# A change to a kernel

A Trainium2 kernel in Tile for eight cores. Each change is traced through the code before it is run; then its result is given, and at the end why.

## The inputs

From the reference program:

~~~python
kernel_name = 'mk_seq_preln_d1_jaxref_r8_8a84ef'
~~~

The reference program's inputs, by name, type and shape, before any split over the cores:

~~~text
L0_attn_x: bfloat16 [8, 512, 128]
L0_attn_W_qkv: bfloat16 [384, 128]
L0_attn_b_qkv: bfloat16 [384]
L0_attn_W_proj: bfloat16 [128, 128]
L0_attn_b_proj: bfloat16 [128]
L0_ffn_Wg: bfloat16 [128, 8]
L0_ffn_alpha: bfloat16 [8]
L0_ffn_ln_w: bfloat16 [8, 128]
L0_ffn_ln_b: bfloat16 [8, 128]
L0_ffn_fc1_w: bfloat16 [8, 128, 512]
L0_ffn_fc1_b: bfloat16 [8, 512]
L0_ffn_fc2_w: bfloat16 [8, 512, 128]
L0_ffn_fc2_b: bfloat16 [8, 128]
~~~

## The kernel

This version passes the check below.

~~~python
from concourse import mybir, bass
F32 = mybir.dt.float32
BF = mybir.dt.bfloat16
ALU = mybir.AluOpType
ACTF = mybir.ActivationFunctionType
ENG = mybir.EngineType
EPS = 1e-5
RLO, RHI = 1e-36, 1e25
Q = 32
def input_shard_spec():
    return {"L0_attn_x": (("core_a", "core_b", "hbm"), None, None)}
def kernel(tc, ins, outs):
    nc = tc.nc
    out = outs[0]
    x_d = ins["L0_attn_x"]
    with (
        tc.sbuf_pool(name="const", bufs=1) as cp,
        tc.sbuf_pool(name="work", bufs=2) as wp,
        tc.sbuf_pool(name="pp", bufs=8) as ppool,
        tc.psum_pool(name="ps", bufs=2) as ps,
        tc.manual_schedule(engines={ENG.PE, ENG.Activation, ENG.DVE, ENG.Pool, ENG.SP}),
    ):
        x_sb = cp.tile([128, 4, 128], BF, name="x_sb")
        xv = x_d[0, :, :].rearrange("(i p) c -> p i c", p=128)
        wq_nat = cp.tile([128, 3, 128], BF, name="wq_nat")
        bqk = cp.tile([128, 3], BF, name="bqk")
        wp_nat = cp.tile([128, 128], BF, name="wp_nat")
        bv_b = cp.tile([128, 128], BF, name="bv_b")
        bp_b = cp.tile([128, 128], BF, name="bp_b")
        al_b = cp.tile([128, 8], BF, name="al_b")
        lnw = cp.tile([128, 8], BF, name="lnw")
        lnb = cp.tile([128, 8], BF, name="lnb")
        wg_sb = cp.tile([128, 8], BF, name="wg_sb")
        fc1n = cp.tile([128, 8, 512], BF, name="fc1n")
        fcb = [cp.tile([128, 512], BF, name=f"fcb{z}") for z in range(3)]
        fc2w = cp.tile([128, 8, 4, 128], BF, name="fc2w")
        fc2b = cp.tile([128, 128], BF, name="fc2b")
        cbp = [cp.tile([128, 128], BF, name=f"cbp{z}") for z in range(4)]
        dum = cp.tile([128, 512], BF, name="dum")
        nc.vector.memset(dum[:], 0.0)
        def load_fcb(e):
            nc.sync.dma_start(out=fcb[e % 3][127:128, :], in_=ins["L0_ffn_fc1_b"][e : e + 1, :])
        for z in range(3):
            nc.vector.memset(fcb[z][:], 0.0)
        with nc.allow_non_contiguous_dma(reason="small vectors"):
            nc.sync.dma_start(out=x_sb[:, 0:2, :], in_=xv[:, 0:2, :])
            nc.scalar.dma_start(
                out=wq_nat[:],
                in_=ins["L0_attn_W_qkv"][:, :].rearrange("(a p) c -> p a c", p=128),
            )
            nc.sync.dma_start(out=x_sb[:, 2:4, :], in_=xv[:, 2:4, :])
            nc.scalar.dma_start(
                out=bqk[:], in_=ins["L0_attn_b_qkv"][:].rearrange("(a p) -> p a", p=128)
            )
            nc.sync.dma_start(
                out=bv_b[:],
                in_=ins["L0_attn_b_qkv"][256:384].unsqueeze(0).broadcast_to([128, 128]),
            )
            nc.sync.dma_start(out=lnw[:], in_=ins["L0_ffn_ln_w"][:, :].rearrange("e c -> c e"))
            nc.sync.dma_start(out=lnb[:], in_=ins["L0_ffn_ln_b"][:, :].rearrange("e c -> c e"))
            nc.sync.dma_start(out=wp_nat[:], in_=ins["L0_attn_W_proj"][:, :])
            nc.sync.dma_start(
                out=bp_b[:], in_=ins["L0_attn_b_proj"][:].unsqueeze(0).broadcast_to([128, 128])
            )
            nc.sync.dma_start(out=wg_sb[:], in_=ins["L0_ffn_Wg"][:, :])
            for z in range(3):
                load_fcb(z)
            for h in range(2):
                nc.sync.dma_start(
                    out=fc1n[:, 4 * h : 4 * h + 4, :],
                    in_=ins["L0_ffn_fc1_w"][4 * h : 4 * h + 4, :, :].rearrange("e c f -> c e f"),
                )
            nc.sync.dma_start(
                out=al_b[:], in_=ins["L0_ffn_alpha"][:].unsqueeze(0).broadcast_to([128, 8])
            )
            for h in range(4):
                nc.sync.dma_start(
                    out=fc2w[:, 2 * h : 2 * h + 2, :, :],
                    in_=ins["L0_ffn_fc2_w"][2 * h : 2 * h + 2, :, :].rearrange(
                        "e (j p) h -> p e j h", p=128
                    ),
                )
        nc.scalar.preload_act_table(ACTF.Exp)
        ident = cp.tile([128, 128], BF, name="ident")
        nc.gpsimd.memset(ident[:], 0.0)
        nc.gpsimd.affine_select(
            out=ident[:], in_=ident[:], compare_op=ALU.not_equal, fill=1.0, base=0,
            pattern=[[-1, 128]], channel_multiplier=1,
        )
        m8c = cp.tile([128, 8, 2], BF, name="m8c")
        nc.gpsimd.memset(m8c[:], 1.0)
        nc.gpsimd.affine_select(
            out=m8c[:], in_=m8c[:], compare_op=ALU.is_ge, fill=0.0, base=0,
            pattern=[[-8, 8], [-64, 2]], channel_multiplier=1,
        )
        nc.gpsimd.affine_select(
            out=m8c[:], in_=m8c[:], compare_op=ALU.is_ge, fill=0.0, base=7,
            pattern=[[8, 8], [64, 2]], channel_multiplier=-1,
        )
        nhalf = cp.tile([128, 4], F32, name="nhalf")
        nc.gpsimd.memset(nhalf[:], -0.5)
        m8s = cp.tile([128, 8], F32, name="m8s")
        nc.vector.reduce_sum(m8s[:], m8c[:], axis=mybir.AxisListType.X)
        m8 = cp.tile([128, 8, 128], BF, name="m8")
        nc.vector.tensor_copy(m8[:], m8s[:].unsqueeze(2).broadcast_to([128, 8, 128]))
        ffn_on = []
        def misc(shape, dt, nm):
            if ffn_on and nm in ("cT_ps", "fb_ps"):
                return ps.tile(shape, dt, name=nm, tag="o", bufs=1)
            return ps.tile(shape, dt, name=nm, tag="m", bufs=3)
        o_t = {}
        cur = [0, False]
        def new_o(i):
            o_t[i] = ps.tile([128, 512], F32, name="o_ps", tag="o", bufs=1)
            cur[0] = i
        def warm(n, cols=368):
            for _ in range(n):
                nc.tensor.matmul(
                    o_t[cur[0]][:, 144 : 144 + cols], dum[:, 0:128], dum[:, 0:cols],
                    start=not cur[1], stop=not cur[1], skip_group_check=True,
                )
        wT = cp.tile([128, 3, 128], BF, name="wT")
        pT = cp.tile([128, 128], BF, name="pT")
        xnT = cp.tile([128, 4, 128], BF, name="xnT")
        kT = cp.tile([128, 4, 128], BF, name="kT")
        qm = cp.tile([128, 4, 8, 128], BF, name="qm")
        vx = cp.tile([128, 4, 16, 9], BF, name="vx")
        xb = cp.tile([128, 4, 128], F32, name="xb")
        st1 = cp.tile([128, 4, 6], F32, name="st1")
        mv1 = cp.tile([128, 4, 2], F32, name="mv1")
        ve1 = cp.tile([128, 4], F32, name="ve1")
        rs1 = cp.tile([128, 4], F32, name="rs1")
        xn_t, xT_t, qk_t, v_t, qT_t = {}, {}, {}, {}, {}
        def w_transposes():
            wT_ps = misc([128, 3, 128], BF, "wT_ps")
            for a in range(3):
                nc.tensor.transpose(wT_ps[:, a, :], wq_nat[:, a, :], ident[:])
            nc.scalar.copy(wT[:], wT_ps[:])
        def stats_a(i, n=1):
            for k in range(i, i + n):
                nc.vector.bn_stats(st1[:, k, :], x_sb[:, k, :])
        def stats_b(i, n=1):
            stats_c(i, n)
            stats_d(i, n)
            stats_e(i, n)
        def stats_c(i, n=1):
            for k in range(i, i + n):
                nc.vector.bn_aggr(mv1[:, k, :], st1[:, k, :])
        def stats_d(i, n=1):
            nc.vector.tensor_scalar_add(ve1[:, i : i + n], mv1[:, i : i + n, 1], EPS)
        def stats_e(i, n=1):
            nc.gpsimd.tensor_tensor(
                out=rs1[:, i : i + n], in0=ve1[:, i : i + n], in1=nhalf[:, 0:n], op=ALU.pow
            )
        def f_xn(i):
            xn = wp.tile([128, 128], BF, name="xn")
            nc.vector.tensor_scalar(
                out=xn[:], in0=x_sb[:, i, :], scalar1=mv1[:, i, 0:1], scalar2=rs1[:, i : i + 1],
                op0=ALU.subtract, op1=ALU.mult,
            )
            xn_t[i] = xn
        def f_T(i):
            xT_ps = misc([128, 128], BF, "xT_ps")
            nc.tensor.transpose(xT_ps[:], xn_t[i][:], ident[:])
            xT_t[i] = xT_ps
        def f_Tc(i, eng=None):
            if eng is nc.scalar:
                nc.scalar.copy(xnT[:, i, :], xT_t[i][:])
            else:
                nc.vector.tensor_copy(xnT[:, i, :], xT_t[i][:])
        def f_qk(i):
            q_ps = misc([128, 128], F32, "q_ps")
            nc.tensor.matmul(q_ps[:], wT[:, 0, :], xnT[:, i, :])
            k_ps = misc([128, 128], F32, "k_ps")
            nc.tensor.matmul(k_ps[:], wT[:, 1, :], xnT[:, i, :])
            qk_t[i] = (q_ps, k_ps)
        def f_v(i):
            v_ps = misc([128, 128], F32, "v_ps")
            nc.tensor.matmul(v_ps[:], xnT[:, i, :], wT[:, 2, :])
            v_t[i] = v_ps
        def f_kc(i, eng=None):
            if eng is nc.scalar:
                nc.scalar.activation(kT[:, i, :], qk_t[i][1][:], ACTF.Identity, bias=bqk[:, 1:2])
            else:
                nc.vector.tensor_scalar(
                    out=kT[:, i, :], in0=qk_t[i][1][:], scalar1=bqk[:, 1:2], scalar2=None,
                    op0=ALU.add,
                )
        def f_qc(i):
            qT = wp.tile([128, 128], BF, name="qT")
            nc.vector.tensor_scalar(
                out=qT[:], in0=qk_t[i][0][:], scalar1=bqk[:, 0:1], scalar2=None, op0=ALU.add,
            )
            qT_t[i] = qT
        def f_qm(i, a):
            nc.vector.tensor_tensor(
                out=qm[:, i, 4 * a : 4 * a + 4, :],
                in0=qT_t[i][:].unsqueeze(1).broadcast_to([128, 4, 128]),
                in1=m8[:, 4 * a : 4 * a + 4, :], op=ALU.mult,
            )
        def f_vc(i):
            nc.vector.tensor_tensor(
                out=vx[:, i, :, 0:8], in0=v_t[i][:].rearrange("p (h d) -> p h d", h=16),
                in1=bv_b[:].rearrange("p (h d) -> p h d", h=16), op=ALU.add,
            )
        d0 = cp.tile([128, 128], BF, name="d0")
        me = cp.tile([128, 8, 128], BF, name="me")
        iota8 = cp.tile([128, 8], F32, name="iota8")
        wgp = cp.tile([128, 8], BF, name="wgp")
        w1 = cp.tile([128, 8, 512], BF, name="w1")
        def prep_pad():
            nc.gpsimd.memset(ones[:], 1.0)
            nc.gpsimd.memset(fc2b[:], 0.0)
            for z in range(4):
                nc.gpsimd.memset(cbp[z][:], 0.0)
        def prep_pool():
            nc.gpsimd.affine_select(
                out=d0[:], in_=ident[:], compare_op=ALU.is_gt, fill=-1.0, base=127,
                pattern=[[0, 128]], channel_multiplier=-1,
            )
            nc.gpsimd.memset(d0[:, 127:128], 0.0)
            nc.gpsimd.iota(
                iota8[:], pattern=[[1, 8]], base=0, channel_multiplier=0,
                allow_small_or_imprecise_dtypes=True,
            )
        def load_fc2b():
            nc.sync.dma_start(out=fc2b[0:8, :], in_=ins["L0_ffn_fc2_b"][:, :])
        def prep_me(e, n):
            nc.gpsimd.tensor_tensor(
                out=me[:, e : e + n, :], in0=d0[:].unsqueeze(1).broadcast_to([128, n, 128]),
                in1=lnw[:, e : e + n].unsqueeze(2).broadcast_to([128, n, 128]), op=ALU.mult,
            )
            nc.gpsimd.tensor_copy(me[:, e : e + n, 127:128], lnb[:, e : e + n].unsqueeze(2))
        def prep_xb(i):
            nc.gpsimd.tensor_tensor(out=xb[:, i, :], in0=x_sb[:, i, :], in1=bp_b[:], op=ALU.add)
        s_small, w1_t = {}, {}
        def small_pe():
            pT_ps = misc([128, 128], BF, "pT_ps")
            nc.tensor.transpose(pT_ps[:], wp_nat[:], ident[:])
            wgp_ps = misc([128, 8], F32, "wgp_ps")
            nc.tensor.matmul(wgp_ps[:], d0[:], wg_sb[:])
            s_small[0] = (pT_ps, wgp_ps)
        def small_dve():
            pT_ps, wgp_ps = s_small[0]
            nc.vector.tensor_copy(pT[:], pT_ps[:])
            nc.vector.tensor_copy(wgp[:], wgp_ps[:])
        def prep_pe(e):
            w1_ps = misc([128, 512], F32, "w1_ps")
            nc.tensor.matmul(w1_ps[:], me[:, e, :], fc1n[:, e, :])
            w1_t[e] = w1_ps
        def prep_dve(e):
            nc.vector.tensor_tensor(
                out=w1[:, e, :], in0=w1_t[e][:], in1=fcb[e % 3][:], op=ALU.add,
            )
            if e + 3 < 8:
                load_fcb(e + 3)
        hT = cp.tile([128, 4, 128], BF, name="hT")
        acc = cp.tile([128, 4, 128], F32, name="acc")
        comb = cp.tile([128, 4, 8], F32, name="comb")
        PAIRS = []
        for i in range(4):
            PAIRS.append((i, i))
            PAIRS += [(i, j) for j in range(i)]
        NP = len(PAIRS)
        s_t, p_t = {}, {}
        pv_n = [0] * 4
        def qk(k):
            p, a = divmod(k, 2)
            i, j = PAIRS[p]
            s_ps = ps.tile([128, 2, 4, 128], F32, name="s_ps", tag="s", bufs=2)
            for g in range(2):
                nc.tensor.matmul(
                    s_ps[:, g, :, :], kT[64 * g : 64 * g + 64, j, :],
                    qm[64 * g : 64 * g + 64, i, 4 * a : 4 * a + 4, :],
                    tile_position=(64 * g, 0),
                )
            s_t[p, a] = s_ps
        def ex(k):
            p, a = divmod(k, 2)
            i, j = PAIRS[p]
            p_sb = ppool.tile([128, 8, 128], BF, name="p_sb")
            nc.scalar.activation(
                p_sb[:], s_t.pop((p, a))[:].rearrange("p a b t -> p (a b) t"), ACTF.Exp,
                scale=8 ** -0.5,
            )
            if i == j:
                nc.gpsimd.affine_select(
                    out=p_sb[:], in_=p_sb[:], compare_op=ALU.is_ge, fill=0.0, base=0,
                    pattern=[[0, 8], [1, 128]], channel_multiplier=-1,
                )
            p_t[p, a] = p_sb
        def pv(k):
            p, a = divmod(k, 2)
            i, j = PAIRS[p]
            done = pv_n[i]
            pv_n[i] += 1
            if done == 0 and i > 0:
                new_o(i)
            cur[1] = True
            p_sb = p_t.pop((p, a))
            for n in range(8):
                h = (n // 4) * 8 + a * 4 + n % 4
                nc.tensor.matmul(
                    o_t[i][:, 9 * h : 9 * h + 9], p_sb[:, n, :], vx[:, j, h, :],
                    start=(done == 0 and n == 0), stop=(done == 2 * i + 1 and n == 7),
                    skip_group_check=True,
                )
        on_t, oT_t, oTs_t, pr_t, x1_t, mv_t, ab_t, rr_t, h_t, hT_t = ({} for _ in range(10))
        lg_t, c_t, cb_t, cTp_t, cT_t, fb_t, th_t = ({} for _ in range(7))
        chk = cp.tile([128, 4, 17], F32, name="chk")
        ones = cp.tile([128, Q], BF, name="ones")
        rd_t, st_t, dl_t, ix_t = {}, {}, {}, {}
        def o_view(i):
            return o_t[i][:, 0:144].rearrange("p (h d) -> p h d", h=16)
        def rden(i):
            rd_t[i] = chk[:, i, 0:16]
            nc.vector.reciprocal(rd_t[i], o_view(i)[:, :, 8])
        def on_dve(i):
            on_t[i] = wp.tile([128, 16, 8], BF, name="on")
            nc.vector.tensor_tensor(
                out=on_t[i][:], in0=o_view(i)[:, :, 0:8],
                in1=rd_t[i].unsqueeze(2).broadcast_to([128, 16, 8]), op=ALU.mult,
            )
        def oT_pe(i):
            oT_t[i] = misc([128, 128], BF, "oT_ps")
            nc.tensor.transpose(oT_t[i][:], on_t[i][:].rearrange("p h d -> p (h d)"), ident[:])
        def oT_dve(i):
            oTs_t[i] = wp.tile([128, 128], BF, name="oT")
            nc.vector.tensor_copy(oTs_t[i][:], oT_t[i][:])
        def pr_pe(i):
            pr_t[i] = misc([128, 128], F32, "pr_ps")
            nc.tensor.matmul(pr_t[i][:], oTs_t[i][:], pT[:])
        def x1a(i):
            x1_t[i] = wp.tile([128, 128], F32, name="x1", bufs=4)
            nc.vector.tensor_tensor(out=x1_t[i][:], in0=pr_t[i][:], in1=xb[:, i, :], op=ALU.add)
        def x1b(i):
            st_t[i] = wp.tile([128, 6], F32, name="st")
            nc.vector.bn_stats(st_t[i][:], x1_t[i][:])
        def x1c(i):
            mv_t[i] = wp.tile([128, 2], F32, name="mv", bufs=4)
            nc.vector.bn_aggr(mv_t[i][:], st_t[i][:])
        def rr_pool(i):
            ab = wp.tile([128, 2], F32, name="ab", bufs=4)
            nc.gpsimd.tensor_scalar(
                out=ab[:, 0:1], in0=mv_t[i][:, 1:2], scalar1=1.0 + EPS, scalar2=EPS * EPS,
                op0=ALU.mult, op1=ALU.add,
            )
            nc.gpsimd.tensor_scalar_add(ab[:, 1:2], mv_t[i][:, 1:2], EPS)
            ab_t[i] = ab
            rr_t[i] = wp.tile([128, 2], F32, name="rr", bufs=4)
            nc.gpsimd.tensor_tensor(out=rr_t[i][:], in0=ab[:], in1=nhalf[:, 0:2], op=ALU.pow)
        def h_dve(i):
            h_sb = wp.tile([128, 128], BF, name="h_sb")
            nc.vector.tensor_scalar(
                out=h_sb[:], in0=x1_t[i][:], scalar1=mv_t[i][:, 0:1], scalar2=rr_t[i][:, 0:1],
                op0=ALU.subtract, op1=ALU.mult,
            )
            nc.vector.memset(h_sb[:, 127:128], 1.0)
            h_t[i] = h_sb
        def hT_pe(i):
            hT_t[i] = misc([128, 128], BF, "hT_ps")
            nc.tensor.transpose(hT_t[i][:], h_t[i][:], ident[:])
        def hT_dve(i):
            nc.vector.tensor_copy(hT[:, i, :], hT_t[i][:])
        def lg_pe(i):
            lg_t[i] = misc([128, 8], F32, "lg_ps")
            nc.tensor.matmul(lg_t[i][:], hT[:, i, :], wgp[:])
        rat_t = {}
        def rat_pool(i):
            rr = rr_t[i]
            rat_t[i] = wp.tile([128, 1], F32, name="rat", bufs=4)
            nc.gpsimd.tensor_scalar(
                out=rat_t[i][:], in0=rr[:, 1:2], scalar1=rr[:, 0:1], scalar2=ab_t[i][:, 0:1],
                op0=ALU.mult, op1=ALU.mult,
            )
        def chk_pool(i):
            nc.gpsimd.tensor_copy(chk[:, i, 16:17], mv_t[i][:, 1:2])
        chk_b = cp.tile([128, 68], BF, name="chk_b")
        flag = cp.tile([Q, 1], F32, name="flag")
        flags = cp.tile([Q, 8, 1], F32, name="flags")
        bad_i = cp.tile([Q, 1], mybir.dt.int32, name="bad_i")
        chk_t = {}
        def chk_all_pool():
            cl = cp.tile([128, 68], F32, name="cl")
            cv = chk[:].rearrange("p i c -> p (i c)")
            nc.gpsimd.tensor_scalar(
                out=cl[:], in0=cv, scalar1=RLO, scalar2=RHI, op0=ALU.max, op1=ALU.min
            )
            chk_t[1] = (cl, cv)
        def chk_eq_dve():
            cl, cv = chk_t[1]
            nc.vector.tensor_tensor(out=chk_b[:], in0=cl[:], in1=cv, op=ALU.is_equal)
        def chk_pe():
            chk_t[0] = misc([Q, 68], F32, "fb_ps")
            nc.tensor.matmul(chk_t[0][:], ones[:], chk_b[:])
        def chk_dve():
            cnt = cp.tile([Q, 1], F32, name="cnt")
            nc.vector.reduce_sum(cnt[:], chk_t[0][:], axis=mybir.AxisListType.X)
            nc.vector.tensor_scalar(
                out=flag[:], in0=cnt[:], scalar1=128 * 68 - 0.5, scalar2=None, op0=ALU.is_lt
            )
        def bad_dve():
            nc.vector.reduce_max(bad_i[:], flags[:, :, 0], axis=mybir.AxisListType.X)
        def gate_dve(i):
            m8v = wp.tile([128, 8], F32, name="m8v")
            nc.vector.max(m8v[:], lg_t[i][:])
            ix_t[i] = wp.tile([128, 8], mybir.dt.uint32, name="ix", bufs=4)
            nc.vector.max_index(ix_t[i][:], m8v[:], lg_t[i][:])
            dl_t[i] = wp.tile([128, 1], F32, name="dl", bufs=4)
            nc.vector.scalar_tensor_tensor(
                out=dl_t[i][:], in0=m8v[:, 0:1], scalar=m8v[:, 1:2], in1=rat_t[i][:],
                op0=ALU.subtract, op1=ALU.mult,
            )
        def comb_a(i):
            th = wp.tile([128, 1], F32, name="th")
            nc.scalar.activation(th[:], dl_t[i][:], ACTF.Tanh, scale=0.5)
            th_t[i] = th
        def comb_p(i):
            th = th_t[i]
            ixf = wp.tile([128, 2], F32, name="ixf")
            nc.gpsimd.tensor_copy(ixf[:], ix_t[i][:, 0:2])
            ww = wp.tile([128, 2], F32, name="ww")
            nc.gpsimd.tensor_scalar(
                out=ww[:, 0:1], in0=th[:], scalar1=0.5, scalar2=0.5, op0=ALU.mult, op1=ALU.add
            )
            nc.gpsimd.tensor_scalar(
                out=ww[:, 1:2], in0=th[:], scalar1=-0.5, scalar2=0.5, op0=ALU.mult, op1=ALU.add
            )
            c1 = wp.tile([128, 8], F32, name="c1")
            c2 = wp.tile([128, 8], F32, name="c2")
            nc.gpsimd.tensor_scalar(
                out=c1[:], in0=iota8[:], scalar1=ixf[:, 0:1], scalar2=ww[:, 0:1],
                op0=ALU.is_equal, op1=ALU.mult,
            )
            nc.gpsimd.tensor_scalar(
                out=c2[:], in0=iota8[:], scalar1=ixf[:, 1:2], scalar2=ww[:, 1:2],
                op0=ALU.is_equal, op1=ALU.mult,
            )
            nc.gpsimd.tensor_tensor(out=c1[:], in0=c1[:], in1=c2[:], op=ALU.add)
            nc.gpsimd.tensor_tensor(out=comb[:, i, :], in0=c1[:], in1=al_b[:], op=ALU.mult)
            nc.gpsimd.tensor_copy(cbp[i][:, 0:8], comb[:, i, :])
        def cT_pe(i):
            cTp_t[i] = misc([128, 128], BF, "cT_ps")
            nc.tensor.transpose(cTp_t[i][:], cbp[i][:], ident[:])
        def cT_dve(i):
            cT_t[i] = wp.tile([128, 128], BF, name="cT")
            nc.vector.tensor_copy(cT_t[i][:], cTp_t[i][:])
        def fb_pe(i):
            fb_t[i] = misc([128, 128], F32, "fb_ps")
            nc.tensor.matmul(fb_t[i][:], cT_t[i][:], fc2b[:])
        acc2 = cp.tile([128, 4, 128], F32, name="acc2")
        def fb_dve(i):
            nc.vector.tensor_tensor(
                out=acc2[:, i, :], in0=fb_t[i][:], in1=acc2[:, i, :], op=ALU.add,
            )
        mine = cp.tile([128, 4, 128], BF, name="mine")
        every = cp.tile([Q, 4, 8, 128 // Q, 128], BF, name="every")
        hp_t, a_t, y_t = {}, {}, {}
        def fc1(n):
            i, ep = divmod(n, 4)
            h_ps = ps.tile([128, 2, 4, 128], F32, name="h_ps", tag="s", bufs=2)
            for e2 in range(2):
                for j in range(4):
                    nc.tensor.matmul(
                        h_ps[:, e2, j, :], w1[:, 2 * ep + e2, 128 * j : 128 * j + 128],
                        hT[:, i, :],
                    )
            hp_t[n] = h_ps
        def gelu(n):
            a_sb = wp.tile([128, 2, 4, 128], BF, name="a_sb", bufs=3)
            h_ps = hp_t.pop(n)
            for lo, hi in [(0, 1), (1, 2)] if n == 15 else [(0, 2)]:
                nc.scalar.activation(
                    a_sb[:, lo:hi, :, :].rearrange("p a b t -> p (a b t)"),
                    h_ps[:, lo:hi, :, :].rearrange("p a b t -> p (a b t)"),
                    ACTF.Gelu_apprx_tanh,
                )
            a_t[n] = a_sb
        def fc2(n):
            i, ep = divmod(n, 4)
            a_sb = a_t.pop(n)
            for e2 in range(2):
                if e2 == 0 or n == 15:
                    y_ps = misc([128, 2, 128], F32, "y_ps")
                for j in range(4):
                    nc.tensor.matmul(
                        y_ps[:, e2, :], a_sb[:, e2, j, :], fc2w[:, 2 * ep + e2, j, :],
                        start=(j == 0), stop=(j == 3),
                    )
                y_t[n, e2] = y_ps
        def ffn_acc(n):
            i, ep = divmod(n, 4)
            c = [comb[:, i, e : e + 1] for e in (2 * ep, 2 * ep + 1)]
            y = [y_t.pop((n, e2))[:, e2, :] for e2 in range(2)]
            a0, a1 = acc[:, i, :], acc2[:, i, :]
            nc.vector.scalar_tensor_tensor(
                out=a0, in0=y[0], scalar=c[0], in1=x1_t[i][:] if ep == 0 else a0,
                op0=ALU.mult, op1=ALU.add,
            )
            if ep == 0:
                nc.vector.tensor_scalar(
                    out=a1, in0=y[1], scalar1=c[1], scalar2=None, op0=ALU.mult,
                )
            else:
                nc.vector.scalar_tensor_tensor(
                    out=a1, in0=y[1], scalar=c[1], in1=a1, op0=ALU.mult, op1=ALU.add,
                )
            if ep == 3:
                nc.vector.tensor_tensor(out=mine[:, i, :], in0=a0, in1=a1, op=ALU.add)
        new_o(0)
        warm(8)
        w_transposes()
        stats_a(0, 2)
        stats_c(0, 2)
        stats_d(0)
        stats_d(1)
        stats_e(0)
        stats_e(1)
        nc.gpsimd.memset(vx[:, :, :, 8:9], 1.0)
        prep_pool()
        f_xn(0)
        stats_a(2)
        f_xn(1)
        stats_a(3)
        stats_c(2, 2)
        stats_d(2, 2)
        stats_e(2, 2)
        warm(4, 128)
        f_T(0)
        f_T(1)
        f_Tc(0, nc.scalar)
        f_qk(0)
        f_qc(0)
        f_Tc(1)
        f_kc(0, nc.scalar)
        f_qm(0, 0)
        f_qm(0, 1)
        prep_me(0, 4)
        f_qk(1)
        warm(2, 256)
        qk(0)
        f_qc(1)
        f_kc(1)
        qk(1)
        f_qm(1, 0)
        f_qm(1, 1)
        f_v(0)
        f_xn(2)
        warm(2)
        NB = lambda f, *a: (lambda: f(*a))
        PE = {
            0: [NB(f_T, 2), NB(f_v, 1), NB(warm, 2)],
            1: [NB(f_qk, 2), NB(warm, 1)],
            2: [NB(small_pe), NB(warm, 2)],
            3: [NB(f_v, 2)],
            4: [NB(prep_pe, 0), NB(oT_pe, 0)],
            5: [NB(f_T, 3), NB(warm, 1, 128)],
            6: [NB(f_qk, 3), NB(prep_pe, 1), NB(warm, 1, 128)],
            7: [NB(pr_pe, 0), NB(f_v, 3)],
            8: [NB(prep_pe, 2), NB(oT_pe, 1)],
            9: [NB(prep_pe, 3)],
            10: [NB(pr_pe, 1), NB(warm, 1, 256)],
            11: [NB(prep_pe, 4)],
            12: [NB(hT_pe, 0), NB(prep_pe, 5), NB(warm, 1, 256)],
            13: [NB(lg_pe, 0)],
            14: [NB(prep_pe, 6), NB(oT_pe, 2)],
            15: [NB(pr_pe, 2), NB(warm, 1, 256)],
            16: [NB(hT_pe, 1), NB(warm, 1, 256)],
            17: [NB(lg_pe, 1), NB(prep_pe, 7)],
            18: [NB(hT_pe, 2), NB(warm, 1)],
            19: [NB(lg_pe, 2)],
        }
        DV = {
            0: [NB(f_Tc, 2), NB(f_vc, 0)],
            1: [NB(f_qc, 2), NB(f_kc, 2), NB(f_qm, 2, 0), NB(f_vc, 1)],
            2: [NB(f_qm, 2, 1), NB(small_dve)],
            3: [NB(rden, 0), NB(on_dve, 0), NB(f_vc, 2), NB(prep_xb, 0), NB(prep_xb, 1)],
            4: [NB(prep_dve, 0), NB(oT_dve, 0)],
            5: [NB(f_Tc, 3)],
            6: [NB(f_qc, 3), NB(f_kc, 3), NB(prep_dve, 1), NB(prep_pad), NB(load_fc2b)],
            7: [NB(rden, 1), NB(on_dve, 1), NB(f_vc, 3), NB(f_qm, 3, 0)],
            8: [NB(x1a, 0), NB(oT_dve, 1), NB(x1b, 0), NB(f_qm, 3, 1), NB(x1c, 0),
                NB(rr_pool, 0), NB(rat_pool, 0), NB(chk_pool, 0), NB(prep_dve, 2), NB(prep_xb, 2), NB(prep_xb, 3)],
            9: [NB(prep_dve, 3)],
            10: [NB(h_dve, 0), NB(x1a, 1)],
            11: [NB(x1b, 1), NB(prep_dve, 4), NB(x1c, 1)],
            12: [NB(hT_dve, 0), NB(prep_dve, 5)],
            13: [NB(rden, 2), NB(on_dve, 2), NB(gate_dve, 0), NB(rr_pool, 1), NB(rat_pool, 1), NB(chk_pool, 1)],
            14: [NB(prep_dve, 6), NB(oT_dve, 2)],
            15: [NB(h_dve, 1), NB(x1a, 2)],
            16: [NB(x1b, 2), NB(hT_dve, 1), NB(x1c, 2), NB(rr_pool, 2), NB(rat_pool, 2), NB(chk_pool, 2)],
            17: [NB(gate_dve, 1), NB(prep_dve, 7), NB(h_dve, 2), NB(comb_p, 0)],
            18: [NB(hT_dve, 2)],
            19: [NB(gate_dve, 2)],
        }
        AC = {17: [NB(comb_a, 0)]}
        PV_AT = {5: 4, 6: 3, 9: 8, 10: 7, 15: 14, 16: 13}
        for k in range(20):
            for f in AC.get(k, []):
                f()
            ex(k)
            if k + 2 < 20:
                qk(k + 2)
            else:
                fc1(k - 18)
            if k >= 2 and k not in (4, 8, 14):
                pv(PV_AT.get(k, k - 2))
            if k == 4:
                f_xn(3)
                prep_me(4, 4)
            for f in PE[k]:
                f()
            if k in (4, 8, 14):
                pv(k - 2)
            for f in DV[k]:
                f()
        pv(18)
        pv(19)
        rden(3)
        on_dve(3)
        ffn_on.append(1)
        FPE = {
            0: [NB(oT_pe, 3), NB(cT_pe, 0)],
            1: [NB(pr_pe, 3), NB(fb_pe, 0)],
            3: [NB(cT_pe, 1)],
            4: [NB(fb_pe, 1)],
            5: [NB(hT_pe, 3)],
            6: [NB(cT_pe, 2), NB(lg_pe, 3)],
            8: [NB(fb_pe, 2)],
            10: [NB(chk_pe)],
            12: [NB(cT_pe, 3)],
            13: [NB(fb_pe, 3)],
        }
        FDV = {
            0: [NB(oT_dve, 3), NB(cT_dve, 0)],
            1: [NB(x1a, 3), NB(fb_dve, 0), NB(x1b, 3)],
            2: [NB(x1c, 3), NB(rr_pool, 3), NB(rat_pool, 3)],
            3: [NB(cT_dve, 1), NB(h_dve, 3), NB(chk_pool, 3), NB(chk_all_pool)],
            5: [NB(hT_dve, 3), NB(fb_dve, 1)],
            6: [NB(cT_dve, 2), NB(gate_dve, 3)],
            9: [NB(fb_dve, 2), NB(chk_eq_dve)],
            10: [NB(chk_dve)],
            12: [NB(cT_dve, 3)],
            13: [NB(bad_dve), NB(fb_dve, 3)],
        }
        FAC = {
            1: [NB(comb_a, 1), NB(comb_p, 1)],
            3: [NB(comb_a, 2), NB(comb_p, 2)],
            10: [NB(comb_a, 3), NB(comb_p, 3)],
        }
        GUARD = (ENG.PE, ENG.Activation, ENG.DVE, ENG.Pool, ENG.SP)
        def send(cc, i):
            g = every[:, i, :, :, :]
            inc = cc.remote_dma_broadcast_einops(
                g, mine[:, i, :], remote_sem=cc.sems[i],
                repeat="R (p q) f -> S p R q f", sizes={"p": Q},
            )
            cc.wait_inc(cc.sems[i], inc, acquire=[g])
            nc.sync.dma_start(out=ov[i], in_=g.rearrange("p r q c -> p r (q c)"))
        ov = out[:, :, :].rearrange("b (i p q) c -> i p b (q c)", p=Q, q=128 // Q)
        with tc.collective(
            replica_groups=[list(range(8))], shared_outs=[every[:], flags[:]], sems=5
        ) as cc:
            for n in range(16):
                for f in FAC.get(n, []):
                    f()
                gelu(n)
                if n + 2 < 16:
                    fc1(n + 2)
                fc2(n)
                for f in FPE.get(n, []):
                    f()
                ffn_acc(n)
                for f in FDV.get(n, []):
                    f()
                if n == 10:
                    inc = cc.remote_dma_broadcast_einops(
                        flags[:], flag[:], remote_sem=cc.sems[4], repeat="R p f -> S p R f",
                    )
                    cc.wait_inc(cc.sems[4], inc, acquire=[flags[:]])
                if n == 15:
                    bad = nc.values_load(
                        bad_i[0:1, 0:1], engines=GUARD, min_val=0, max_val=1,
                        skip_runtime_bounds_check_because="a maximum of comparison results",
                    )
                if n % 4 == 3:
                    send(cc, n // 4)
        def shifted_tile(i):
            new_o(i)
            for h in range(16):
                g, j = divmod(h, 8)
                s_ps = ps.tile([128, 2, 4, 128], F32, name="s_ps", tag="s", bufs=2)
                nc.tensor.matmul(
                    s_ps[:, 0, 0 : i + 1, :], qm[64 * g : 64 * g + 64, i, j, :],
                    kT[64 * g : 64 * g + 64, 0 : i + 1, :], tile_position=(64 * g, 0),
                )
                lg = wp.tile([128, 4, 128], F32, name="l_sb")
                nc.scalar.mul(lg[:, 0 : i + 1, :], s_ps[:, 0, 0 : i + 1, :], 8 ** -0.5)
                nc.gpsimd.affine_select(
                    out=lg[:, i, :], in_=lg[:, i, :], compare_op=ALU.is_ge, fill=-3e38, base=0,
                    pattern=[[-1, 128]], channel_multiplier=1,
                )
                lf = lg[:, 0 : i + 1, :].rearrange("p i s -> p (i s)")
                nm = wp.tile([128, 1], F32, name="nm")
                nc.vector.reduce_max(nm[:], lf, axis=mybir.AxisListType.X)
                nc.vector.tensor_scalar(
                    out=nm[:], in0=nm[:], scalar1=-1.0, scalar2=None, op0=ALU.mult
                )
                pr = wp.tile([128, 4, 128], BF, name="pf")
                nc.scalar.activation(
                    pr[:, 0 : i + 1, :].rearrange("p i s -> p (i s)"), lf, ACTF.Exp, bias=nm[:]
                )
                for k in range(i + 1):
                    t_ps = misc([128, 128], BF, "t_ps")
                    nc.tensor.transpose(t_ps[:], pr[:, k, :], ident[:])
                    t_sb = wp.tile([128, 128], BF, name="t_sb")
                    nc.vector.tensor_copy(t_sb[:], t_ps[:])
                    nc.tensor.matmul(
                        o_t[i][:, 9 * h : 9 * h + 9], t_sb[:], vx[:, k, h, :],
                        start=(h == 0 and k == 0), stop=(h == 15 and k == i),
                        skip_group_check=True,
                    )
            for f in (rden, on_dve, oT_pe, oT_dve, pr_pe, x1a, x1b, x1c, rr_pool, rat_pool,
                      h_dve, hT_pe, hT_dve, lg_pe, gate_dve, comb_a, comb_p):
                f(i)
        with tc.If(bad, preferred_fallthrough_block=False):
            for i in range(4):
                shifted_tile(i)
            with tc.collective(
                replica_groups=[list(range(8))], shared_outs=[every[:]], sems=4
            ) as cc:
                for n in range(16):
                    fc1(n)
                    gelu(n)
                    fc2(n)
                    ffn_acc(n)
                    if n % 4 == 0:
                        for f in (cT_pe, cT_dve, fb_pe, fb_dve):
                            f(n // 4)
                    if n % 4 == 3:
                        send(cc, n // 4)
~~~

## The check

Each version is built for the chip and then run in the instruction-level simulator with its race detector on. The run must end, and the outputs must be finite and agree with the reference within bounds. A version can fail by a data race, a semaphore race, a deadlock, NaN or inf, wrong values, a read of memory that it has not written, or a refusal by the build. The simulator fills memory that was never written with NaN and refuses most reads of bytes that still belong to an earlier tile. Tile gives a tile its slot at its first write; tiles of one tag take their slots in the order in which the code first writes them, while other ready work may be reordered; a deadlock over slots is found when the kernel is built.

## Change 1, to the kernel above

~~~diff
--- before.py
+++ after.py
@@ -105,8 +105,10 @@
         nc.vector.tensor_copy(m8[:], m8s[:].unsqueeze(2).broadcast_to([128, 8, 128]))
         ffn_on = []
         def misc(shape, dt, nm):
-            if ffn_on and nm in ("cT_ps", "fb_ps"):
+            if ffn_on and nm != "y_ps":
                 return ps.tile(shape, dt, name=nm, tag="o", bufs=1)
+            return ps.tile(shape, dt, name=nm, tag="m", bufs=3)
+        def misc2(shape, dt, nm):
             return ps.tile(shape, dt, name=nm, tag="m", bufs=3)
         o_t = {}
         cur = [0, False]
@@ -450,30 +452,42 @@
             nc.tensor.matmul(fb_t[i][:], cT_t[i][:], fc2b[:])
         acc2 = cp.tile([128, 4, 128], F32, name="acc2")
         def fb_dve(i):
-            nc.vector.tensor_tensor(
-                out=acc2[:, i, :], in0=fb_t[i][:], in1=acc2[:, i, :], op=ALU.add,
-            )
+            if i < 2:
+                nc.vector.tensor_copy(acc2[:, i, :], fb_t[i][:])
+            else:
+                nc.vector.tensor_tensor(
+                    out=acc2[:, i, :], in0=fb_t[i][:], in1=acc2[:, i, :], op=ALU.add,
+                )
         mine = cp.tile([128, 4, 128], BF, name="mine")
         every = cp.tile([Q, 4, 8, 128 // Q, 128], BF, name="every")
         hp_t, a_t, y_t = {}, {}, {}
         def fc1(n):
             i, ep = divmod(n, 4)
-            h_ps = ps.tile([128, 2, 4, 128], F32, name="h_ps", tag="s", bufs=2)
+            if n == 2:
+                h = [misc2([128, 4, 128], F32, "h2_ps") for _ in range(2)]
+            else:
+                h_ps = ps.tile([128, 2, 4, 128], F32, name="h_ps", tag="s", bufs=2)
+                h = [h_ps[:, 0, :, :], h_ps[:, 1, :, :]]
             for e2 in range(2):
                 for j in range(4):
                     nc.tensor.matmul(
-                        h_ps[:, e2, j, :], w1[:, 2 * ep + e2, 128 * j : 128 * j + 128],
+                        h[e2][:, j, :], w1[:, 2 * ep + e2, 128 * j : 128 * j + 128],
                         hT[:, i, :],
                     )
-            hp_t[n] = h_ps
+            hp_t[n] = h if n == 2 else h_ps
         def gelu(n):
             a_sb = wp.tile([128, 2, 4, 128], BF, name="a_sb", bufs=3)
             h_ps = hp_t.pop(n)
-            for lo, hi in [(0, 1), (1, 2)] if n == 15 else [(0, 2)]:
+            if n == 2:
+                parts = [(0, 1, h_ps[0][:]), (1, 2, h_ps[1][:])]
+            elif n == 15:
+                parts = [(z, z + 1, h_ps[:, z, :, :]) for z in range(2)]
+            else:
+                parts = [(0, 2, h_ps[:].rearrange("p a b t -> p (a b) t"))]
+            for lo, hi, src in parts:
                 nc.scalar.activation(
                     a_sb[:, lo:hi, :, :].rearrange("p a b t -> p (a b t)"),
-                    h_ps[:, lo:hi, :, :].rearrange("p a b t -> p (a b t)"),
-                    ACTF.Gelu_apprx_tanh,
+                    src.rearrange("p b t -> p (b t)"), ACTF.Gelu_apprx_tanh,
                 )
             a_t[n] = a_sb
         def fc2(n):
@@ -497,7 +511,7 @@
                 out=a0, in0=y[0], scalar=c[0], in1=x1_t[i][:] if ep == 0 else a0,
                 op0=ALU.mult, op1=ALU.add,
             )
-            if ep == 0:
+            if ep == 0 and i >= 2:
                 nc.vector.tensor_scalar(
                     out=a1, in0=y[1], scalar1=c[1], scalar2=None, op0=ALU.mult,
                 )
@@ -567,8 +581,8 @@
             15: [NB(pr_pe, 2), NB(warm, 1, 256)],
             16: [NB(hT_pe, 1), NB(warm, 1, 256)],
             17: [NB(lg_pe, 1), NB(prep_pe, 7)],
-            18: [NB(hT_pe, 2), NB(warm, 1)],
-            19: [NB(lg_pe, 2)],
+            18: [],
+            19: [NB(cT_pe, 0)],
         }
         DV = {
             0: [NB(f_Tc, 2), NB(f_vc, 0)],
@@ -588,10 +602,11 @@
             13: [NB(rden, 2), NB(on_dve, 2), NB(gate_dve, 0), NB(rr_pool, 1), NB(rat_pool, 1), NB(chk_pool, 1)],
             14: [NB(prep_dve, 6), NB(oT_dve, 2)],
             15: [NB(h_dve, 1), NB(x1a, 2)],
-            16: [NB(x1b, 2), NB(hT_dve, 1), NB(x1c, 2), NB(rr_pool, 2), NB(rat_pool, 2), NB(chk_pool, 2)],
-            17: [NB(gate_dve, 1), NB(prep_dve, 7), NB(h_dve, 2), NB(comb_p, 0)],
-            18: [NB(hT_dve, 2)],
-            19: [NB(gate_dve, 2)],
+            16: [NB(x1b, 2), NB(hT_dve, 1), NB(x1c, 2)],
+            17: [NB(gate_dve, 1), NB(prep_dve, 7), NB(comb_p, 0), NB(rr_pool, 2), NB(rat_pool, 2),
+                 NB(chk_pool, 2)],
+            18: [],
+            19: [NB(cT_dve, 0)],
         }
         AC = {17: [NB(comb_a, 0)]}
         PV_AT = {5: 4, 6: 3, 9: 8, 10: 7, 15: 14, 16: 13}
@@ -615,38 +630,50 @@
             for f in DV[k]:
                 f()
         pv(18)
+        fb_pe(0)
+        fb_dve(0)
+        h_dve(2)
         pv(19)
+        hT_pe(2)
+        hT_dve(2)
         rden(3)
         on_dve(3)
+        fc1(2)
         ffn_on.append(1)
         FPE = {
-            0: [NB(oT_pe, 3), NB(cT_pe, 0)],
-            1: [NB(pr_pe, 3), NB(fb_pe, 0)],
-            3: [NB(cT_pe, 1)],
-            4: [NB(fb_pe, 1)],
-            5: [NB(hT_pe, 3)],
-            6: [NB(cT_pe, 2), NB(lg_pe, 3)],
-            8: [NB(fb_pe, 2)],
+            0: [NB(oT_pe, 3)],
+            1: [NB(pr_pe, 3)],
+            2: [NB(cT_pe, 1)],
+            3: [NB(fb_pe, 1)],
+            4: [NB(lg_pe, 2)],
+            6: [NB(hT_pe, 3)],
+            7: [NB(lg_pe, 3)],
+            8: [NB(cT_pe, 2)],
+            9: [NB(fb_pe, 2)],
             10: [NB(chk_pe)],
-            12: [NB(cT_pe, 3)],
-            13: [NB(fb_pe, 3)],
+            11: [NB(cT_pe, 3)],
+            12: [NB(fb_pe, 3)],
         }
         FDV = {
-            0: [NB(oT_dve, 3), NB(cT_dve, 0)],
-            1: [NB(x1a, 3), NB(fb_dve, 0), NB(x1b, 3)],
-            2: [NB(x1c, 3), NB(rr_pool, 3), NB(rat_pool, 3)],
-            3: [NB(cT_dve, 1), NB(h_dve, 3), NB(chk_pool, 3), NB(chk_all_pool)],
-            5: [NB(hT_dve, 3), NB(fb_dve, 1)],
-            6: [NB(cT_dve, 2), NB(gate_dve, 3)],
-            9: [NB(fb_dve, 2), NB(chk_eq_dve)],
+            0: [NB(oT_dve, 3)],
+            1: [NB(x1a, 3), NB(x1b, 3)],
+            2: [NB(x1c, 3), NB(rr_pool, 3), NB(rat_pool, 3), NB(cT_dve, 1)],
+            3: [NB(fb_dve, 1)],
+            4: [NB(gate_dve, 2), NB(chk_pool, 3), NB(chk_all_pool)],
+            5: [NB(h_dve, 3), NB(chk_eq_dve)],
+            6: [NB(hT_dve, 3)],
+            7: [NB(gate_dve, 3)],
+            8: [NB(cT_dve, 2)],
+            9: [NB(fb_dve, 2)],
             10: [NB(chk_dve)],
-            12: [NB(cT_dve, 3)],
-            13: [NB(bad_dve), NB(fb_dve, 3)],
+            11: [NB(cT_dve, 3)],
+            12: [NB(fb_dve, 3)],
+            13: [NB(bad_dve)],
         }
         FAC = {
             1: [NB(comb_a, 1), NB(comb_p, 1)],
-            3: [NB(comb_a, 2), NB(comb_p, 2)],
-            10: [NB(comb_a, 3), NB(comb_p, 3)],
+            7: [NB(comb_a, 2), NB(comb_p, 2)],
+            11: [NB(comb_a, 3), NB(comb_p, 3)],
         }
         GUARD = (ENG.PE, ENG.Activation, ENG.DVE, ENG.Pool, ENG.SP)
         def send(cc, i):
@@ -665,7 +692,7 @@
                 for f in FAC.get(n, []):
                     f()
                 gelu(n)
-                if n + 2 < 16:
+                if 0 < n < 14:
                     fc1(n + 2)
                 fc2(n)
                 for f in FPE.get(n, []):
@@ -723,6 +750,7 @@
             for f in (rden, on_dve, oT_pe, oT_dve, pr_pe, x1a, x1b, x1c, rr_pool, rat_pool,
                       h_dve, hT_pe, hT_dve, lg_pe, gate_dve, comb_a, comb_p):
                 f(i)
+        ffn_on.clear()
         with tc.If(bad, preferred_fallthrough_block=False):
             for i in range(4):
                 shifted_tile(i)
@@ -733,8 +761,11 @@
                     fc1(n)
                     gelu(n)
                     fc2(n)
+                    if n < 2:
+                        for f in (cT_pe, cT_dve, fb_pe, fb_dve):
+                            f(n)
                     ffn_acc(n)
-                    if n % 4 == 0:
+                    if n in (8, 12):
                         for f in (cT_pe, cT_dve, fb_pe, fb_dve):
                             f(n // 4)
                     if n % 4 == 3:
~~~

### Trace

1. Hunks in order.
- `misc`: after `ffn_on`, all names but `y_ps` go to PSUM tag "o" (1 buffer). New `misc2` always uses "m" (3 buffers).
- `fb_dve`: a copy into `acc2` for i < 2, an add otherwise.
- `fc1`/`gelu`: block 2 uses two one-bank `h2_ps` tiles in "m" instead of a two-bank "s" tile.
- `ffn_acc`: initialises `acc2` only for i >= 2.
- Main loop: `hT_pe(2)`, `lg_pe(2)`, `h_dve(2)`, `hT_dve(2)` and `gate_dve(2)` leave k=17..19; `cT_pe(0)` and `cT_dve(0)` enter k=19; `rr_pool(2)`, `rat_pool(2)` and `chk_pool(2)` move to k=17.
- Tail: `fb_pe(0)`, `fb_dve(0)`, `h_dve(2)`, `hT_pe(2)`, `hT_dve(2)` and `fc1(2)`.
- FPE/FDV/FAC are reshuffled; the fc1 guard becomes `0 < n < 14`.
- Fallback: `ffn_on.clear()`, and a new bias order.

2. PSUM space. "s" is 2 x 4 KiB, 4 banks; "o" 1 bank; "m" 3 banks: 8 of 8. `h2_ps` is [128, 4, 128] fp32, 2 KiB, the size `w1_ps` already gave to "m". No growth.

3. Shapes in `fc1` and `gelu`. For n=2, `h[e2][:, j, :]` slices a tile to [128,128]; otherwise it slices the view `h_ps[:, 0, :, :]`, which is [128,4,128]. Each matmul writes 128 fp32 columns inside one bank. Gelu's sources: n=2 gives [128,4,128] per half; n=15 the same; otherwise "p a b t -> p (a b) t" gives [128,8,128], then "p b t -> p (b t)" gives 1024 columns, matching `a_sb[:, 0:2]`. Halves give 512 against 512. ScalarE reading PSUM is legal.

4. Does any fc1 go missing or come twice? k=18 and 19 issue `fc1(0)` and `fc1(1)`; the tail issues `fc1(2)`; n=1 issues `fc1(3)`, n=2 issues 4, n=13 issues 15. All sixteen occur once, each before its gelu. Data: `fc1(2)` reads `w1` 4 and 5 (`prep_dve` at k=12 at the latest) and `hT[:, 0]` (k=12).

5. Slots of "s": order 0, 1, 3, 4, 5... `fc1(3)` needs `gelu(0)`, issued at n=0; `fc1(4)` needs `gelu(1)`; `fc1(5)` needs `gelu(3)`, which precedes it at n=3; `fc1(15)` needs `gelu(13)`, earlier in the same trip. No cycle.

6. Slots of "m" around the seam: `lg_ps`(1), `w1_ps`(7), `cT_ps`(0), `fb_ps`(0), `hT_ps`(2), h2a, h2b, y0, y1, y2. Readers in DVE order: `gate_dve(1)`, `prep_dve(7)`, `cT_dve(0)`, `fb_dve(0)`, `hT_dve(2)`; each is issued before the write that needs its slot, and their inputs come earlier on PE. Could y1 wait on h2a? Under strict rotation y1 takes h2a's slot and needs `gelu(2)`. ACT order is `gelu(0)`, `comb_a(1)`, `gelu(1)`, `gelu(2)`. `gelu(2)` needs `fc1(2)`, already on PE before `fc2(0)`, and a third `a_sb` buffer, which `bufs=3` supplies. `comb_a(1)` needs `dl_t[1]` from k=17. So `fc2(1)` may be late, but nothing it waits for waits on it.

7. Slot of "o", one buffer: o_ps(3), oT(3), pr(3), cT(1), fb(1), lg(2), hT(3), lg(3), cT(2), fb(2), chk, cT(3), fb(3). Each needs the former's readers issued first:
- oT(3) n=0: `rden(3)` and `on_dve(3)` stand before the loop.
- pr(3) n=1: `oT_dve(3)` n=0.
- cT(1) n=2: `x1a(3)` n=1.
- fb(1) n=3: `cT_dve(1)` n=2.
- lg(2) n=4: `fb_dve(1)` n=3.
- hT(3) n=6: `gate_dve(2)` n=4.
- lg(3) n=7: `hT_dve(3)` n=6.
- cT(2) n=8: `gate_dve(3)` n=7.
- fb(2) n=9, chk n=10, cT(3) n=11, fb(3) n=12: readers at n=8, 9, 10 and 11.
No tile is opened while another is unread, so the single buffer suffices.

8. Producers of the moved stages. `cT_pe(0)` at k=19 reads `cbp[0]`, zeroed by `prep_pad` at k=6 and filled by `comb_p(0)` at k=17, whose `th` comes from AC 17 and whose `ix` comes from k=13. `fc2b` is loaded at k=6, before `fb_pe(0)`. `h_dve(2)` reads `rr_t[2]` (k=17), `mv_t[2]` and `x1_t[2]` (k=16, 15). `hT[:, 2]` is first read by `fc1(8)` at n=6. `gate_dve(2)` at n=4 has `rat_t[2]` from k=17. `comb_a(2)` at n=7 follows it, and `ffn_acc(8)` needs `comb[2]` at n=8. For tile 3: `x1c` and `rr_pool` n=2, `h_dve` n=5, `hT_dve` n=6, `fc1(12)` n=10, `gate_dve` n=7, comb n=11, `ffn_acc(12)` n=12. Dictionary entries therefore exist when read.

9. Is `acc2` initialised once and never overwritten late? Tile 0: `fb_dve(0)` copies before the loop, and `ffn_acc(0)` takes the else branch and adds. Tile 1: `fb_dve(1)` at n=3 copies; `ffn_acc(4)` at n=4 adds. Tile 2: `ffn_acc(8)` initialises, `fb_dve(2)` at n=9 adds, `ffn_acc(11)` reads. Tile 3: `ffn_acc(12)` precedes `fb_dve(3)` within n=12, since FDV comes after it. Values agree with the old sum up to rounding order.

10. Check path. `chk[:, 0..3, 16]` is written at k=8, 13, 17 and n=4; `chk_all_pool` follows at n=4 on Pool; `chk_eq_dve` n=5; `chk_pe` n=10; `chk_dve` n=10 before the flag broadcast. `rden(3)` fills the last 16 columns before the loop. `bad_dve` stays at n=13, after the flags' `wait_inc`.

11. Could the moved comb work, now behind sends, block a collective? `comb_p(2)` now follows `send(0)` (n=3), `comb_p(3)` follows the flags at n=10. Which engine issues or waits inside the helpers is not printed; `send(0)` depends on `mine[:, 0]` and the flags on `chk_dve`, none of which need later comb work, on any core.

12. Fallback. Would `t_ps` land in "o" and wait on the live `o_t[i]`? `ffn_on.clear()` stands before the `If`, so `misc` returns "m" for them. Block 0: y0, cT, fb fill three "m" slots; `fb_dve(0)` copies, then `ffn_acc(0)` adds. Block 1 does the same for tile 1, with `cbp[1]` from `shifted_tile(1)`. Block 2 opens h2a, h2b after `ffn_acc(1)`, then y2. n=8 and 12 add after initialisation. n=15 uses two y tiles. All slots drain in order.

13. Zero regions: the Trainium skill's PSUM page says a starting matmul clears bits over its whole bank, not data. In `h2_ps` four complete single matmuls share a bank and none is continued, so nothing is lost. Separate tiles keep the banks apart between PE and ACT.

14. Weighing: no fault found. The riskiest new access is the `h2_ps` pair holding two of three "m" slots across y0 and y1; `gelu(2)` needing only the earlier `fc1(2)` closes it. Next is "o" reuse by oT(3), closed by `on_dve(3)` before the loop. A pass is forecast; the residue is the unseen collective helpers.

Verdict before the run: it passes the check (chance of passing: 87 in 100).

### Result

The version passed the check.

## Why change 1 passed

A near version deadlocked:

~~~text
concourse.bass_interp.DeadlockException: Deadlock detected!
Tile t_ps_1295 (needed by I-1296, InstMatmult from kernel.py::742) is waiting for a slot of tag 'o' of pool 'ps' (bufs=1); all of that tag's slots are held by o_ps_1265.
If the tiles on a line above must be live at the same time, raise bufs= for their tag or give some of them another tag.
Core 0, ins I-1298, InstTensorCopy from kernel.py::744 deadlocked waiting for instruction I-1296, InstMatmult from kernel.py::742 to complete in instruction I-1298
Core 0, ins I-1299, InstMatmult from kernel.py::745 deadlocked waiting for instruction I-1298, InstTensorCopy from kernel.py::744 to complete in instruction I-1299
[cut]
~~~

From that version to this one:

~~~diff
--- before.py
+++ after.py
@@ -751,4 +751,5 @@
                       h_dve, hT_pe, hT_dve, lg_pe, gate_dve, comb_a, comb_p):
                 f(i)
+        ffn_on.clear()
         with tc.If(bad, preferred_fallthrough_block=False):
             for i in range(4):
~~~

The widened `misc` test is where this could most easily have broken. Once `ffn_on.append(1)` has run, `nm != "y_ps"` sends every tile that `misc` makes except `y_ps` to tag "o", which has `bufs=1`. The main loop can bear this, because each "o" tile is read before the next one is written.

`shifted_tile` cannot. The tile of `new_o(i)` takes the only "o" slot at its first write, the first matmul into `o_t[i]`, and it stays live until `on_dve(i)`, while `misc([128, 128], BF, "t_ps")` is needed for every `k`. The matmul into `o_t[i]` needs `t_sb`, which is copied from `t_ps`. With `t_ps` in "o", the next transpose after that first matmul waits for `o_ps`, and `o_ps` cannot be released before the remaining matmuls run.

`ffn_on.clear()`, placed before `tc.If`, makes `misc` return tag "m" with `bufs=3` there. The near version differs only by lacking that line. Its message names the pair: `t_ps_1295` waits for tag 'o', held by `o_ps_1265`; copy I-1298 waits for I-1296, and matmul I-1299 waits for I-1298. The rule comes from the message: a tile waits while all slots of its tag are held.

In the kernel before the change, the narrower test `nm in ("cT_ps", "fb_ps")` kept `t_ps` in "m". That the fallback's instructions drain in order is read from the code; whether the bad-flag arm ran is not shown.

On a chip. No chip run of this version is shown, and a pass in the simulator leaves that open.

The trace in hindsight. Step 12 decided it, closing the `t_ps` question with `ffn_on.clear()`, the line the near version lacks.

Step 8 is false in "is first read by `fc1(8)` at n=6": `lg_pe(2)` reads `hT[:, i, :]` for tile 2 at n=4. The write in `hT_dve(2)`, before the loop, still precedes it.

Step 12 is false in "Block 1 does the same for tile 1": the block copies tile 1's bias, but its `ffn_acc(1)` works on tile 0, since `divmod(1, 4)` gives i=0. Tile 1's first add is `ffn_acc(4)`.

Step 11 rested on left-out collective helpers. By default `cc.wait_inc` only declares a coming count and holds no engine, and the pass settles the slot-deadlock doubt for this build.

To carry over. When a trace-time flag widens which PSUM tiles share a one-buffer tag, check every later caller of that helper, fallback arms included, for a tile of that tag still live, and find the line that resets the flag before them.
